# A change to a kernel

A Trainium2 kernel in raw Bass. Each change is traced through the code before it is run; then its result is given, and at the end why.

## The inputs

The reference program's inputs, by name, type and shape:

~~~text
x: float32 [4, 48, 256, 256]
L0_conv_w_hidden: float32 [288, 48, 1, 1]
L0_conv_b_hidden: float32 [288]
L0_conv_w_dw: float32 [288, 1, 3, 3]
L0_conv_b_dw: float32 [288]
L0_conv_gamma: float32 [96]
L0_conv_beta: float32 [96]
L0_conv_w_out: float32 [48, 96, 1, 1]
L0_conv_b_out: float32 [48]
L1_conv_w_in: float32 [288, 48]
L1_conv_w_dw: float32 [288, 1, 3, 3]
L1_conv_fft_mask: float32 [288, 1, 1, 8, 5]
L1_conv_w_out: float32 [48, 144]
L2_conv_w1_off: float32 [48, 48, 3, 3]
L2_conv_b1_off: float32 [48]
L2_conv_w2_off: float32 [4, 48, 1, 1]
L2_conv_b2_off: float32 [4]
L2_conv_w1_mod: float32 [48, 48, 3, 3]
L2_conv_b1_mod: float32 [48]
L2_conv_w2_mod: float32 [48, 48, 1, 1]
L2_conv_b2_mod: float32 [48]
L3_conv_w_in: float32 [192, 48]
L3_conv_w_dw: float32 [192, 1, 3, 3]
L3_conv_fft_w: float32 [48, 1, 1, 8, 5]
L3_conv_w_out: float32 [48, 96]
~~~

## The kernel

This version passes the check below. Parts that the changes do not touch are left out, as marked.

~~~python
import concourse.bass as bass
from concourse import mybir
from contextlib import ExitStack
import numpy as np
F32 = mybir.dt.float32
F32R = mybir.dt.float32r
I32 = mybir.dt.int32
ALU = mybir.AluOpType
ACT = mybir.ActivationFunctionType
AX = mybir.AxisListType
ds = bass.ds
C = 48
CP = C + 1
W = 256
WP = W + 2
GROUPS = 16
PATCH = 8
SROWS = 8
QROWS = 2
QPX = QROWS * W
NQ = SROWS // QROWS
NT = SROWS * W // 128
# ... lines 23 to 29 left out
    rows = [(c, 1, None) for c in range(CP)] + [(c, 0, None) for c in range(CP)]
# ... lines 31 to 43 left out
    for p, (c, _, _) in enumerate(stack_planes()):
# ... lines 45 to 48 left out
    rows = np.array([dy for _, dy, _ in stack_planes()])
# ... lines 50 to 105 left out
    at, where = 0, {}
# ... lines 107 to 116 left out
def allocators(nc, ctx, tag):
    def sb(name, shape, dt=F32):
        return ctx.enter_context(nc.sbuf_tensor(f"{tag}_{name}", shape, dt))
    def pb(name, shape=(128, 512)):
        return ctx.enter_context(nc.psum_tensor(f"{tag}_{name}", list(shape), F32))
    return sb, pb
def semaphores(env, tag, names):
    keys = [("all" if n == "turn" else tag, n) for n in names]
    for k in keys:
        if k not in env.sems:
            env.sems[k] = env.ctx.enter_context(env.nc.semaphore("_".join(k)))
    return [env.sems[k] for k in keys]
def planes(t, b, c0, cn, row, rows, col=0, cols=WP):
    return t[ds(b, 1), c0:c0 + cn, ds(row, rows), col:col + cols].rearrange("a c y x -> (a c) y x")
def shifted(t, b, c0, cn, row, dx):
    flat = t[ds(b, 1), c0:c0 + cn, :, :].rearrange("a c y x -> (a c) (y x)")
    return flat[:, ds(row * WP + dx, SROWS * WP)].rearrange("p (y x) -> p y x", x=WP)
def load_stack(eng, src, b, y, stack, rest, sem):
    for dx in range(3):
        for c, n in ((0, 16), (16, REST - 16)):
            eng.dma_start(rest[dx * REST + c:dx * REST + c + n, :, :], shifted(src, b, LOWC + c, n, y + 2, dx)).then_inc(sem, 16)
    for at, dy in ((0, 1), (CP, 0)):
# ... lines 139 to 147 left out
    for dx in range(3):
        for lo, hi, dy in ((0, CP, 1), (CP, 2 * CP, 0), (2 * CP, 128, 2)):
# ... lines 150 to 152 left out
    nc, B = env.nc, len(images)
# ... lines 154 to 157 left out
    env.fold_calls, env.fold_images = calls + 1, done + B
    with ExitStack() as ctx:
        sb, pb = allocators(nc, ctx, f"f{tag}{b0}")
# ... lines 161 to 205 left out
def credit(eng, *sems, n=1):
    for s in sems:
        eng.sem_inc(s, n * CREDIT)
def conv_pass(pe, out, ws, wr, xs, xr, q, lo, hi):
    r0 = QROWS * q
    for dx in range(3):
# ... lines 212 to 214 left out
        mm = pe.matmul(out, wr[i][0:NREST, lo:hi], xr[j][0:NREST, r0:r0 + QROWS, 0:W], start=False, stop=(i, j) == HALVES[-1])
    return mm
HALVES = ((0, 0), (0, 1), (1, 0))
# ... lines 218 to 223 left out
    for dx in range(3):
# ... lines 225 to 227 left out
    nc, S = env.nc, env.S
    with ExitStack() as ctx:
        sb, pb = allocators(nc, ctx, "st")
# ... lines 231 to 250 left out
def layer0(env, src, dst, p, b, boxes=None):
    nc, B, S = env.nc, env.B, env.S
    U = S // 2
    C2, C6 = 2 * C, 6 * C
    with ExitStack() as ctx:
        sb, pb = allocators(nc, ctx, f"a{b}")
# ... lines 257 to 277 left out
        p_f = [pb("p_f0"), pb("p_f1")]
        p_o, p_c, p_v, p_y = pb("p_o"), pb("p_c"), pb("p_v"), pb("p_y")
        (weights_loaded, fold_ready, folded, w_ready, loaded0, loaded1,
# ... lines 281 to 283 left out
         upper_done, lower_done) = semaphores(env, "a", [
# ... lines 285 to 287 left out
             "t1_ready", "t2_ready", "v_ready", "t3_ready", "y_ready", "res_ready", "stats_done",
             "turn", "cleared", "x_loaded0", "x_loaded1", "stored0", "stored1", "upper_done", "lower_done"])
# ... lines 290 to 295 stand in the diff
            for k in range(8):
                step(0, k, n0 + k, True, k >= 1, k >= 2, k >= 3)
# ... lines 298 to 307 left out
        with nc.Block() as block:
# ... lines 309 to 361 left out
            def _(pe):
# ... lines 363 to 367 left out
                def begin(n0):
                    pe.wait_ge(res_ready, n0)
                    pe.wait_ge(fold_ready, (b + 1) * 2)
                    pe.matmul(p_v[:, 0:C6], fold[:, 0:128], wh[:], start=True, stop=True).then_inc(folded, 1)
                    pe.matmul(p_y[0:NREST, 0:C6], fold[:, 128:NSTK], wh[:], start=True, stop=True).then_inc(folded, 1)
                    pe.wait_ge(w_ready, (b + 1) * 9)
                def conv_qk(k, n, half):
# ... lines 375 to 381 left out
                    for t in range(2):
                        dst_ = bank[:, t * 2 * C2:(t + 1) * 2 * C2]
                        for dx in range(3):
# ... lines 385 to 392 stand in the diff
                            pe.wait_ge(prod_ready, 2 * n - 1)
                        for i in range(2):
                            m = pe.matmul(banks[i][0:NPROD, 0:4 * C2], env.c("products")[64 * h:64 * h + 64, :],
                                          qk[k % 2][64 * h:64 * h + 64, :, i * C2:(i + 1) * C2], start=True, stop=True)
                        m.then_inc(f_ready, 1)
                def step(u, k, n, front, back, back2, back3):
# ... lines 399 to 421 left out
                    if back:
# ... lines 423 to 429 left out
                        conv_pass(pe, p_v[0:C2, :], ws, we, xs[(k - 1) % 2], xe[(k - 1) % 2], 0, 0, C2).then_inc(v_ready, 1)
                        pe.wait_ge(sq_ready, n)
                        pe.wait_ge(res_ready, n - 1)
                        for t in range(4):
# ... lines 434 to 440 stand in the diff
                            m = pe.matmul(p_o[0:C2, 128 * t:128 * t + 128], rs[:, t:t + 1].broadcast_to([128, C2]), env.c("ident"), start=True, stop=True)
# ... lines 442 to 444 left out
            def _(act):
# ... lines 446 to 451 stand in the diff
                        act.wait_ge(qk_ready, 2 * n + half + 1)
                        act.wait_ge(f_ready, 2 * (n - 1))
                        act.activation(qk[k % 2][:, 2 * half:2 * half + 2, :].rearrange("p t c -> p (t c)"),
                                       p_qk[half][:, 0:4 * C2], ACT.Copy).then_inc(qk_copied, 1)
# ... lines 456 to 467 left out
                    if back:
# ... lines 469 to 473 left out
                        act.activation(sd[:], p_y[:, 0:4], ACT.Sqrt, bias=env.eps[:, 0:1]).then_inc(sd_ready, 1)
                    if front:
                        for h in range(2):
                            act.wait_ge(f_ready, 2 * n + h + 1)
# ... lines 478 to 483 stand in the diff
                        act.activation(rb[:], p_o[0:C2, :], ACT.Copy).then_inc(rb_ready, 1)
# ... lines 485 to 489 left out
            def _(dve):
# ... lines 491 to 514 left out
                def step(u, k, n, front, back, back2, back3):
                    if back2:
# ... lines 517 to 522 left out
                        dve.scalar_tensor_tensor(out=rows, in0=p_y[0:CP, :].rearrange("p (y x) -> p y x", x=W), scalar=bo[:, 0:1],
                                                 in1=rows, op0=ALU.add, op1=ALU.add).then_inc(res_ready, 1)
                        dve.wait_ge(res_ready, n - 1)
                        q = n - n_first - 2
# ... lines 527 to 532 stand in the diff
                        dve.reciprocal(rs[:], sd[:]).then_inc(rs_ready, 1)
                    if front:
                        for h in range(2):
                            bank = p_f[1] if h == 0 else p_qk[1]
# ... lines 537 to 548 left out
                    if front:
                        dve.wait_ge(upper_done, 2 * n + 2)
                        dve.wait_ge(v_ready, n - 1)
# ... lines 552 to 569 stand in the diff
        x, xr, out = sb("x", [CP, SROWS, WP]), sb("xr", [CP, SROWS, WP]), sb("out", [CP, SROWS, WP])
        win, w = sb("win", [CP, NC]), sb("w", [CP, NC])
        fold = sb("fold", [CP, 128])
        dwc = sb("dwc", [112, 3, 9])
        diag = sb("diag", [112, sum(PE_TAPS), 112])
        mask40, mask = sb("mask40", [40, NC]), sb("mask", [128, NC])
        wo1, wo2 = sb("wo1", [96, CP]), sb("wo2", [112, CP])
# ... lines 577 to 587 stand in the diff
        (weights_loaded, zeroed, diag_ready, mask_mm, mask_ready, fold_ready, folded, w_ready,
         x_loaded, xt_ready, xr_loaded, in_ready, in_copied, f_ready, masked, inv_ready, z_ready, z_copied,
         zrow_ready, conv_ready, chain, acc_ready, gelu_ready, mul_ready, y_ready, res_ready,
         stats_done, out_free, stored, cleared, turn) = semaphores(env, "b", [
             "weights_loaded", "zeroed", "diag_ready", "mask_mm", "mask_ready", "fold_ready", "folded",
# ... lines 593 to 609 stand in the diff
                for t, v in ((win[:], p["win"]), (mask40[:], p["mask"]), (wo1[:], p["wo"][0:96, :]), (wo2[HI, :], p["wo"][96:144, :])):
                    sp.dma_start(t, v).then_inc(weights_loaded, 16)
                for g in range(3):
# ... lines 613 to 623 stand in the diff
                start(pool, out_free, 1)
                with pool.Fori(0, S1) as s:
                    pool.wait_ge(res_ready, (b * S1 + s + 2) * NQ)
# ... lines 627 to 632 left out
                    pool.sem_inc(out_free, 1)
                pool.dma_start(dst[b, :, 0, :], src[b, :, 0, :]).then_inc(cleared, 16)
                pool.dma_start(dst[b, :, H + 1:H + 9, :], src[b, :, H + 1:H + 9, :]).then_inc(cleared, 16)
# ... lines 636 to 669 stand in the diff
                            pe.wait_ge(in_copied, n * NT + t)
                            pe.matmul(p_in[:, 0:NC], xt[:, t, :], w[:], start=True, stop=True).then_inc(in_ready, 1)
# ... lines 672 to 675 left out
                        if front and 2 <= t < NT + 2:
                            k = t - 2
                            pe.wait_ge(masked, n * NT + k + 1)
                            if k % 4 == 0:
                                pe.wait_ge(z_copied, n * 12 + 3 * (k // 4))
                            for g in range(3):
# ... lines 682 to 739 stand in the diff
                                          ALU.mult).then_inc(diag_ready, 1)
                dve.wait_ge(mask_mm, b + 1)
# ... lines 742 to 801 stand in the diff
    R2 = 2 * C
    with ExitStack() as ctx:
        sb, pb = allocators(nc, ctx, f"i{b}")
# ... lines 805 to 808 left out
        acc = [sb(f"acc{i}", [128, 2, SROWS + 1, R2]) for i in range(2)]
# ... lines 810 to 817 left out
        CHAIN = 2 * (SROWS - 2)
# ... lines 819 to 821 left out
        def pipeline(eng, begin, step):
            n0, l0 = b * S + 2, b * (S // 2)
            begin(n0, l0 + 1)
            step(n0, 0, l0 + 1, True, True)
            with eng.Fori(0, S // 2 - 1) as u:
                step(n0 + u * 2 + 1, 1, l0 + u + 1, False, True)
                step(n0 + u * 2 + 2, 0, l0 + u + 2, False, True)
            step(n0 + S - 1, 1, l0 + S // 2, False, False)
# ... lines 830 to 862 left out
                def begin(n0, load):
                    pe.wait_ge(fold_ready, (b + 1) * 2)
                    pe.matmul(p_n[:, 0:CP], fold[:], env.c("ident")[0:CP, 0:CP], start=True, stop=True).then_inc(turned, 1)
                    pe.wait_ge(norm_ready, b + 1)
                    tokens(n0, 0, load)
# ... lines 868 to 894 left out
                def step(n, par, load, first, more):
                    if more:
                        halves(n + 1, 1 - par)
# ... lines 898 to 909 left out
                def begin(n0, load):
                    dve.wait_ge(p_ready, n0 * 4)
                    make_fold(dve, env, "c", b, fold[:], 128, fold_ready, b * 2)
                    dve.wait_ge(turned, b + 1)
                    dve.tensor_copy(norm[:], p_n[0:CP, 0:CP]).then_inc(norm_ready, 1)
                    halves(n0, 0)
# ... lines 916 to 941 left out
class Spill:
    def __init__(self, env):
        U = env.S // 2
        self.idx = env.nc.dram_tensor("spill_idx", [env.B, U, 128, 2 * NT * 4], I32, kind="Internal").ap()
        self.wt = env.nc.dram_tensor("spill_wt", [env.B, U, 128, 2 * NT * 16], F32, kind="Internal").ap()
        self.rec = env.nc.dram_tensor("spill_rec", [env.B, U, 128, 2 * NT * C], F32, kind="Internal").ap()
def layer2_front(env, src, p, spill, b):
    nc, S, H = env.nc, env.S, env.H
    U = S // 2
    TRAIN, MINP = 128.0, 2.0
    NS = 4 + C
    HT = NT // 2
    N2 = 2 * NT
    with ExitStack() as ctx:
        sb, pb = allocators(nc, ctx, f"c{b}")
# ... lines 957 to 969 left out
        pos, base = sb("pos", [128, N2, 2, 2]), sb("base", [128, N2, 2, 2])
# ... lines 971 to 973 left out
        at = sb("at", [128, N2, 2, 2])
        idxf = sb("idxf", [128, N2, 2, 2])
        idx = [sb(f"idx{i}", [128, N2 * 4], I32) for i in range(2)]
        wt = [sb(f"wt{i}", [128, N2, 4, 2, 2]) for i in range(2)]
# ... lines 978 to 988 left out
        def pipeline(eng, begin, step):
            n0, l0 = b * S + 2, b * U
            begin(n0)
            step(0, n0, 0, l0 + 1, True)
            step(0, n0 + 1, 1, l0 + 1, False)
            with eng.Fori(1, U) as u:
                step(u, n0 + u * 2, 0, l0 + u + 1, False)
                step(u, n0 + u * 2 + 1, 1, l0 + u + 1, False)
# ... lines 997 to 1035 left out
                def begin(n0):
                    pe.wait_ge(fold_ready, (b + 1) * 8)
                    for dx in range(3):
                        for k, dy in enumerate((1, 0, 2)):
                            mm = pe.matmul(p_g[0][:, 96 * dx:96 * dx + 96], folds[:, k, :], w1[:, 3 * dy + dx, :], start=(k == 0), stop=(k == 2))
                    mm.then_inc(folded, 1)
                    for dx in range(3):
                        mm = pe.matmul(p_g[1][0:NREST, 0:96], foldr[:, dx, :], w1[:, 6 + dx, :], start=(dx == 0), stop=(dx == 2))
                    mm.then_inc(folded, 1)
                    pe.wait_ge(w_ready, (b + 1) * 2)
# ... lines 1046 to 1053 left out
                def step(u, n, par, load, first):
                    pe.wait_ge(loaded[par], load * STACK_LOAD)
                    for q in range(NQ):
                        pe.wait_ge(gelu_ready, n * NQ + q - 1)
                        conv_full(pe, p_g[q % 2][0:96, :], wst, wrs, stack[par], rest[par], q, 0, 96).then_inc(conv_ready, 1)
                        if q:
                            second(n, par, q - 1)
                        elif not first:
                            second(n - 1, 1 - par, NQ - 1)
# ... lines 1063 to 1067 left out
                def step(u, n, par, load, first):
                    for q in range(NQ):
                        act.wait_ge(conv_ready, n * NQ + q + 1)
                        act.wait_ge(second_done, n * NQ + q - 1)
                        act.activation(act1[q % 2][:], p_g[q % 2][0:96, :], ACT.Gelu).then_inc(gelu_ready, 1)
# ... lines 1073 to 1081 left out
                def begin(n0):
                    make_fold(dve, env, "c", b, fold[:], NSTK, fold_ready, b * 8)
                    dve.wait_ge(fold_ready, b * 8 + 2)
                    for k in range(3):
                        dve.tensor_tensor(folds[:, k, :], fold[:, 0:128], env.c("block")[:, 128 * k:128 * k + 128], ALU.mult).then_inc(fold_ready, 1)
                        dve.tensor_tensor(foldr[:, k, :], fold[:, 128:NSTK], env.c("rblock")[:, NREST * k:NREST * k + NREST], ALU.mult).then_inc(fold_ready, 1)
                    dve.wait_ge(folded, 2 * (b + 1))
                    dve.tensor_copy(wst[:].rearrange("p d o -> p (d o)"), p_g[0][:, 0:288]).then_inc(w_ready, 1)
                    dve.tensor_copy(wrs[:], p_g[1][0:NREST, 0:96]).then_inc(w_ready, 1)
# ... lines 1091 to 1137 left out
                def take(n, par):
                    for h in range(2):
                        dve.wait_ge(second_done, n * NQ + 2 * h + 2)
                        at_ = NT * par + HT * h
                        dve.tensor_tensor(sub[:, at_:at_ + HT, :], p_s[par][h][:, 0:HT * NS].rearrange("p (t c) -> p t c", c=NS),
                                          b2[:].unsqueeze(1).broadcast_to([128, HT, NS]), ALU.add).then_inc(s_copied, 1)
# ... lines 1144 to 1156 left out
class Boxes:
    NB = 4
    def __init__(self, env, ctx, src, dst, table, spill, b):
        self.env, self.src, self.dst, self.spill, self.b = env, src, dst, spill, b
        self.flat = table.rearrange("x y c -> (x y c)").rearrange("(n o) -> n o", o=1)
        sb, _ = allocators(env.nc, ctx, f"e{b}")
# ... lines 1163 to 1165 left out
        self.wt = [sb(f"wt{i}", [128, NT * 16]) for i in range(2)]
        self.rec = [sb(f"rec{i}", [128, NT, C]) for i in range(2)]
        self.out = [sb(f"out{i}", [CP, SROWS, WP]) for i in range(2)]
# ... lines 1169 to 1177 stand in the diff
        self.n0 = b * (4 * env.S) + CREDIT
        self.U = env.S // 2
# ... lines 1180 to 1212 left out
    def gather(self, pool, lo, hi):
        with pool.Fori(lo // 2, hi // 2) as v:
            for i in range(2):
                pool.wait_ge(self.idx_loaded[i], (self.b * (self.U // 2) + v + 1) * 16)
                for k in range(8):
# ... lines 1218 to 1220 left out
                    for t in range(4):
                        for j in range(4):
                            at = (k * 4 + t) * 4 + j
                            pool.indirect_dma_start(out=self.got[k % 4][:, t, j * REC:(j + 1) * REC], out_offset=None, in_=self.flat,
                                                    in_offset=bass.IndirectOffsetOnAxis(ap=self.idx[i][:, at:at + 1], axis=0)
                                                    ).then_inc(self.gathered[k % 4][t // 2], 16)
# ... lines 1227 to 1255 stand in the diff
    def turn(self, pe, n, k, bank):
        pe.wait_ge(self.v_ready, n + 1)
        for t in range(4):
            mm = pe.matmul(bank[0:CP, 128 * t:128 * t + 128], self.val[k % 2][:, t, :], self.env.c("ident"), start=True, stop=True)
# ... lines 1260 to 1267 left out
        rows = self.out[i][:, QROWS * q:QROWS * (q + 1), 1:1 + W]
# ... lines 1269 to 1271 left out
def layer3(env, src, dst, p, b, boxes=None, half=0):
    nc, S = env.nc, env.S
    U = S // 2
    HID = 96
    NO = 2 * HID
    SLOTS = 8
    HT = NT // 2
    with ExitStack() as ctx:
        sb, pb = allocators(nc, ctx, f"d{b}")
# ... lines 1281 to 1292 left out
        g1 = [sb(f"g1{i}", [HID, QPX]) for i in range(2)]
# ... lines 1294 to 1307 left out
        loaded, x_loaded, stored = [loaded0, loaded1], [x_loaded0, x_loaded1], [stored0, stored1]
        first = b * S + 2
# ... lines 1310 to 1312 left out
        def pipeline(eng, begin, step):
            begin(first)
            for r in range(4):
                step(0, r, first + r, True, r > 0, True)
            if S > 8:
                with eng.Fori(1, S // 4 - 1) as v:
                    for r in range(4):
                        step(v, r, first + v * 4 + r, True, True, True)
            for r in range(4):
                step(S // 4 - 1, r, first + S - 4 + r, True, True, r < 3)
            step(S // 4, 0, first + S, False, True, False)
        def unit(v, r, j):
            return boxes.n0 + half * (4 * U) + v * 8 + (2 * r + j), 2 * r + j, v + half * (U // 2)
        with nc.Block() as block:
# ... lines 1327 to 1379 left out
                def begin(n0):
                    pe.wait_ge(fold_ready, (b + 1) * 2)
                    pe.matmul(p_1[0][:, 0:NO], fold[:, 0:128], win[:], start=True, stop=True).then_inc(folded, 1)
                    pe.matmul(p_2[0][0:NREST, 0:NO], fold[:, 128:NSTK], win[:], start=True, stop=True).then_inc(folded, 1)
                    pe.wait_ge(w_ready, (b + 1) * 8)
# ... lines 1385 to 1432 left out
                def begin(n0):
                    act.wait_ge(loaded0, (b * U + 1) * STACK_LOAD)
                    take_upper(0, n0 * NQ, 0)
# ... lines 1436 to 1456 left out
            def _(dve):
# ... lines 1458 to 1486 left out
                def step(v, r, n, front, back, more):
# ... lines 1488 to 1494 left out
                    def residual(h, j):
# ... lines 1496 to 1499 left out
                        rows = out[1 - k][:, :, c0:c0 + 64].rearrange("p y (t x) -> p t y x", x=16)
                        dve.tensor_tensor(rows, p_c[j][0:CP, :].rearrange("p (t y x) -> p t y x", y=SROWS, x=16), rows, ALU.add).then_inc(res_ready, 1)
                    for i in range(SLOTS):
                        if boxes and back and i == 0:
                            for j in range(2):
                                at, place, pair = unit(v, (r - 1) % 4, j)
# ... lines 1506 to 1512 stand in the diff
                            if i >= 4:
# ... lines 1514 to 1529 left out
def build(nc, where, xp, cst, out, **w):
    B, H = xp.shape[0], xp.shape[2] - 10
    env = Env()
    env.nc, env.B, env.S, env.H = nc, B, H // SROWS, H
    with ExitStack() as ctx:
        env.ctx = ctx
        const = ctx.enter_context(nc.sbuf_tensor("const", [128, cst.shape[1]], F32))
        env.sems, env.fold_calls, env.fold_images = {}, 0, 0
        env.box_stats = (env.S + 1) * SROWS
        env.stats = ctx.enter_context(nc.sbuf_tensor("stats", [CP, env.box_stats + env.S * NQ, 6], F32))
        env.norm = {t: [ctx.enter_context(nc.sbuf_tensor(f"{n}_{t}", [CP, B], F32)) for n in ("r", "nmr")] for t in "abcd"}
        env.eps = ctx.enter_context(nc.sbuf_tensor("eps", [128, 1], F32))
# ... lines 1542 to 1544 left out
        env.c = c
# ... lines 1546 to 1587 left out
def kernel(x, **inputs):
# ... lines 1589 to 1595 left out
    B, _, H, _ = x.shape
# ... lines 1597 to 1645 left out
~~~

## The check

Each version is built for the chip and then run in the instruction-level simulator with its race detector on. The run must end, and the outputs must be finite and agree with the reference within bounds. A version can fail by a data race, a semaphore race, a deadlock, NaN or inf, wrong values, a read of memory that it has not written, or a refusal by the build. The simulator fills memory that was never written with NaN and refuses most reads of bytes that still belong to an earlier tile. The race detector takes semaphore waits and drains, with what follows from them, as order. Queue order serves between TensorE's matmuls and transposes, except in the row-tile case below; on another engine it does not order a compute instruction's write after an earlier compute instruction's read, whatever the distance. It also counts as data races, when nothing orders them, two engines on one PSUM bank and 32-partition quadrant, reads included; two matmuls from different row tiles of one tiling mode into one bank and quadrant; and two Pool instructions in which different Q7 cores both read or both write the same 16 partitions, the cores being counted from each operand's start partition. A wait on an engine's compute instruction covers its earlier compute instructions. Most reads of SBUF or PSUM bytes last written under another tensor's name are refused, padding included.

## Change 1, to the kernel above

~~~diff
--- before.py
+++ after.py
@@ -290,6 +290,7 @@
         loaded, stored, x_loaded = [loaded0, loaded1], [stored0, stored1], [x_loaded0, x_loaded1]
         NLOAD = 6 + 12
         n_first = b * (4 * S) + CREDIT
+        spare = p_f[0][:, 4 * C2:4 * C2 + 64]
         def pipeline(eng, begin, step):
             n0 = b * (4 * S) + CREDIT
             begin(n0)
@@ -385,8 +386,10 @@
                             pe.matmul(dst_, st[:, row, dx + 128 * t:dx + 128 * t + 128], wst[:, dx, 0:2 * C2], start=(dx == 0), stop=False)
                         m = pe.matmul(dst_, rt[:, row, 128 * t:128 * t + 128], wrs[:, 0:2 * C2], start=False, stop=True)
                     m.then_inc(qk_ready, 1)
-                def transforms(n, k):
+                def transforms(n, k, back2):
                     pe.wait_ge(qk_copied, 2 * (n + 1))
+                    if boxes and back2:
+                        pe.wait_ge(boxes.weighted, n - 2 - 4 * S + 1)
                     for h in range(2):
                         banks = p_f if h == 0 else p_qk
                         if h == 0:
@@ -434,7 +437,7 @@
                             m = pe.matmul(p_y[:, t:t + 1], sq[:, 128 * t:128 * t + 128], env.c("mean96"), start=True, stop=True)
                         m.then_inc(var_ready, 1)
                     if front:
-                        transforms(n, k)
+                        transforms(n, k, back2)
                     if back:
                         pe.wait_ge(rs_ready, n)
                         for t in range(4):
@@ -446,6 +449,8 @@
                 if b == 0:
                     credit(act, o_copied, sq_ready, sd_ready, rb_ready, t2_ready)
                     credit(act, qk_copied, qh_copied, upper_done, n=2)
+                if boxes:
+                    boxes.weigh_credit(act)
                 act.wait_ge(weights_loaded, 16 * NLOAD * (b + 1))
                 def step(u, k, n, front, back, back2, back3):
                     def copy_qk(half):
@@ -478,6 +483,8 @@
                             act.wait_ge(prod_ready, 2 * n + h - 1)
                             bank = p_f[0] if h == 0 else p_qk[0]
                             act.activation(qh[:, h, :, :].rearrange("p t c -> p (t c)"), bank[0:NPROD, 0:4 * C2], ACT.Copy).then_inc(qh_copied, 1)
+                    if boxes and back:
+                        boxes.weigh(act, u if 1 <= k < 8 else u - 1, (k - 1) % 8, n - 1 - 4 * S, spare)
                     if back:
                         act.wait_ge(b_ready, n)
                         act.wait_ge(t1_ready, n - 1)
@@ -527,6 +534,8 @@
                         dve.bn_stats(env.stats[:, ds(q, 1), :].rearrange("p e k -> p (e k)"), rows).then_inc(stats_done, 1)
                     if boxes and back3:
                         boxes.residual(dve, (k - 3) % 8, n - 3 - 4 * S, p_c, u)
+                    if boxes and back2:
+                        boxes.blend(dve, u if 2 <= k < 8 else u - 1, (k - 2) % 8, n - 2 - 4 * S, spare)
                     if back:
                         dve.wait_ge(sd_ready, n)
                         dve.wait_ge(b_ready, n - 1)
@@ -552,18 +561,27 @@
                         r0 = QROWS * (k % 4)
                         lower(dve, xs[k % 2][1][:], stack[k // 4][:, r0:r0 + QROWS, :], xs[k % 2][0][:], lower_done)
                         lower(dve, xe[k % 2][1][:], rest[k // 4][:, r0:r0 + QROWS, 0:W], xe[k % 2][0][:], lower_done)
-                    if boxes and back2:
-                        boxes.blend(dve, u if 2 <= k < 8 else u - 1, (k - 2) % 8, n - 2 - 4 * S)
                 pipeline(dve, begin, step)
 def layer1(env, src, dst, p, b):
-    nc, B, S, H = env.nc, env.B, env.S, env.H
+    nc, S, H = env.nc, env.S, env.H
     S1 = S + 1
     NC = 304
+    PX = SROWS * W
     LO, M = (0, 96, 192), (96, 96, 112)
-    PE_TAPS = (4, 4, 3)
-    SLOTS = 20
-    CHAIN = NQ * sum(9 - t - 1 for t in PE_TAPS)
+    PE_TAPS = (3, 3, 2)
+    ORDER = (0, 2, 1)
+    SLOTS = 19
+    LINKS = [9 - PE_TAPS[g] - 1 for g in ORDER]
+    CHAIN = sum(LINKS)
     HI = slice(64, 112)
+    firsts = [(g, q) for g in ORDER for q in range(NQ)]
+    taps = [(i, k) for i, (g, q) in enumerate(firsts) for k in range(PE_TAPS[g])]
+    tap_slot = [j // 2 if j < 28 else 14 + j - 28 for j in range(len(taps))]
+    assert len(taps) == 32
+    take_slot = [1 + max(s for (j, _), s in zip(taps, tap_slot) if j == i) for i in range(len(firsts))]
+    link_slot = [6 + j for j in range(CHAIN)]
+    LATE = 16
+    assert link_slot[0] >= take_slot[3] and link_slot[LINKS[0]] >= take_slot[7] and link_slot[sum(LINKS[:2])] >= LATE
     with ExitStack() as ctx:
         sb, pb = allocators(nc, ctx, f"b{b}")
         xt = sb("xt", [CP, NT, 128])
@@ -577,11 +595,8 @@
         ys = [sb(f"ys{i}", [128, NC]) for i in range(2)]
         ym = [sb(f"ym{i}", [128, NC]) for i in range(2)]
         z = [[sb(f"z{i}{g}", [112, SROWS + 2, WP]) for g in range(3)] for i in range(2)]
-        zero = sb("zero", [112, 2, WP])
-        acc = [[sb(f"acc{i}{g}", [112, QPX]) for g in range(3)] for i in range(2)]
-        ga, gc = sb("ga", [96, QPX]), sb("gc", [112, QPX])
-        g1 = [sb(f"g1{i}", [96, QPX]) for i in range(2)]
-        g2 = [sb(f"g2{i}", [112, QPX]) for i in range(2)]
+        acc = [sb(f"acc{g}", [112, PX]) for g in range(3)]
+        ga, gc = sb("ga", [96, PX]), sb("gc", [112, PX])
         p_in, p_f, p_y = pb("p_in"), pb("p_f"), pb("p_y")
         p_z = [pb(f"p_z{g}") for g in range(3)]
         p_conv = [pb(f"p_conv{i}") for i in range(2)]
@@ -593,17 +608,20 @@
              "w_ready", "x_loaded", "xt_ready", "xr_loaded", "in_ready", "in_copied", "f_ready", "masked",
              "inv_ready", "z_ready", "z_copied", "zrow_ready", "conv_ready", "chain", "acc_ready",
              "gelu_ready", "mul_ready", "y_ready", "res_ready", "stats_done", "out_free", "stored", "cleared", "turn"])
+        first = b * S1 + 2
         def start(eng, sem, per_strip):
             if b == 0:
                 eng.sem_inc(sem, 2 * per_strip)
         def pipeline(eng, begin, step):
-            n0 = b * S1 + 2
-            begin(n0)
-            step(n0, 0, True, True, False)
-            with eng.Fori(0, S // 2) as u:
-                step(n0 + u * 2 + 1, 1, False, True, True)
-                step(n0 + u * 2 + 2, 0, False, True, True)
-            step(n0 + S1, 1, False, False, True)
+            begin(first)
+            step(first, 0, True, False, False, True)
+            step(first + 1, 1, True, True, False, True)
+            with eng.Fori(1, S // 2) as u:
+                step(first + u * 2, 0, True, True, True, True)
+                step(first + u * 2 + 1, 1, True, True, True, True)
+            step(first + S, 0, True, True, True, False)
+            step(first + S + 1, 1, False, True, True, False)
+            step(first + S + 2, 0, False, False, True, False)
         with nc.Block() as block:
             @block.sync
             def _(sp):
@@ -613,11 +631,11 @@
                     sp.dma_start(dwc[0:M[g], g, :], p["dw"][LO[g]:LO[g] + M[g], :]).then_inc(weights_loaded, 16)
                 with sp.Fori(0, S1) as s:
                     sp.wait_ge(xt_ready, b * S1 + s + 2)
+                    sp.sem_inc(turn, 1)
                     sp.dma_start(x[:], planes(src, b, 0, CP, s * SROWS + 1, SROWS)).then_inc(x_loaded, 16)
             @block.gpsimd
             def _(pool):
                 pool.memset(out[:], 0.0).then_inc(zeroed, 1)
-                pool.memset(zero[:], 0.0).then_inc(zeroed, 1)
                 for i in range(2):
                     for g in range(3):
                         pool.memset(z[i][g][:], 0.0).then_inc(zeroed, 1)
@@ -636,34 +654,35 @@
                 pool.wait_ge(cleared, 32 * (b + 1))
             @block.tensor
             def _(pe):
-                for sem, k in ((in_ready, NT), (f_ready, NT), (inv_ready, NT), (z_ready, 4), (conv_ready, 12), (y_ready, NQ)):
+                for sem, k in ((in_ready, NT), (f_ready, NT), (inv_ready, NT), (conv_ready, 12), (y_ready, NQ)):
                     start(pe, sem, k)
                 pe.wait_ge(weights_loaded, 16 * 7 * (b + 1))
                 pe.matmul(p_f[:, 0:NC], env.c("maskmap"), mask40[:], start=True, stop=True).then_inc(mask_mm, 1)
                 pe.wait_ge(mask_ready, b + 1)
                 pe.wait_ge(diag_ready, sum(PE_TAPS) * (b + 1))
                 def begin(n0):
-                    pe.wait_ge(res_ready, n0 * NQ)
                     pe.wait_ge(fold_ready, (b + 1) * 2)
                     pe.matmul(p_y[:, 0:NC], fold[:], win[:], start=True, stop=True).then_inc(folded, 1)
                     pe.wait_ge(w_ready, b + 1)
-                def step(n, par, first, front, back):
-                    m = n - 1
+                def step(n, par, front, mid, end, more):
+                    m, l = n - 1, n - 2
                     for t in range(SLOTS):
-                        if back and t < NT and t % 4 < 3:
-                            q, g = t // 4, t % 4
-                            i = 3 * q + g
-                            if t == 0:
-                                pe.wait_ge(z_copied, n * 12)
-                                pe.wait_ge(zrow_ready, n * 3)
-                            pe.wait_ge(acc_ready, m * 12 + i - 1)
-                            base = sum(PE_TAPS[:g])
-                            for k in range(PE_TAPS[g]):
+                        if mid:
+                            for (i, k), s in zip(taps, tap_slot):
+                                if s != t:
+                                    continue
+                                g, q = firsts[i]
+                                if i == k == 0:
+                                    pe.wait_ge(z_copied, n * 12)
+                                    pe.wait_ge(zrow_ready, n * 3)
+                                if k == 0:
+                                    pe.wait_ge(acc_ready, m * 12 + i - 1)
                                 dy, dx = divmod(k, 3)
-                                mm = pe.matmul(p_conv[i % 2][0:M[g], :], diag[0:M[g], base + k, 0:M[g]],
+                                mm = pe.matmul(p_conv[i % 2][0:M[g], :], diag[0:M[g], sum(PE_TAPS[:g]) + k, 0:M[g]],
                                                z[1 - par][g][0:M[g], QROWS * q + dy:QROWS * (q + 1) + dy, dx:dx + W],
                                                start=(k == 0), stop=(k == PE_TAPS[g] - 1))
-                            mm.then_inc(conv_ready, 1)
+                                if k == PE_TAPS[g] - 1:
+                                    mm.then_inc(conv_ready, 1)
                         if front and t < NT:
                             if t == 0:
                                 pe.wait_ge(xt_ready, n + 1)
@@ -682,58 +701,61 @@
                                 mm = pe.matmul(p_z[g][0:M[g], k % 4 * 128:k % 4 * 128 + 128], ym[k % 2][:, LO[g]:LO[g] + M[g]],
                                                env.c("idft"), start=True, stop=True)
                             mm.then_inc(inv_ready, 1)
-                        if back and t >= 6 and (t - 6) % 4 == 0:
-                            q = (t - 6) // 4
-                            pe.wait_ge(mul_ready, m * 8 + 2 * q + 2)
-                            pe.wait_ge(res_ready, m * NQ + q)
-                            pe.matmul(p_y[0:CP, :], wo1[:], g1[q % 2][:], start=True, stop=False)
-                            pe.matmul(p_y[0:CP, :], wo2[HI, :], g2[q % 2][HI, :], start=False, stop=True).then_inc(y_ready, 1)
+                        if end and 7 <= t < 11:
+                            q = t - 7
+                            pe.wait_ge(mul_ready, l * 2 + 2)
+                            pe.wait_ge(res_ready, l * NQ + q)
+                            pe.matmul(p_y[0:CP, :], wo1[:], ga[:, QPX * q:QPX * (q + 1)], start=True, stop=False)
+                            pe.matmul(p_y[0:CP, :], wo2[HI, :], gc[HI, QPX * q:QPX * (q + 1)], start=False, stop=True).then_inc(y_ready, 1)
                 pipeline(pe, begin, step)
             @block.scalar
             def _(act):
-                for sem, k in ((xt_ready, 1), (in_copied, NT), (z_copied, 12), (zrow_ready, 3), (gelu_ready, 8)):
+                for sem, k in ((xt_ready, 1), (in_copied, NT), (z_copied, 12), (zrow_ready, 3), (gelu_ready, 2)):
                     start(act, sem, k)
-                act.wait_ge(zeroed, 8 * (b + 1))
-                def step(n, par, first, front, back):
-                    m = n - 1
+                act.wait_ge(zeroed, 7 * (b + 1))
+                def turn_x(n):
+                    act.wait_ge(x_loaded, (n - 1) * 16)
+                    act.wait_ge(in_ready, n * NT)
+                    act.activation(xt[:].rearrange("p t (y x) -> p t y x", x=16),
+                                   x[:, :, 1:1 + W].rearrange("p y (t x) -> p t y x", x=16), ACT.Copy).then_inc(xt_ready, 1)
+                def step(n, par, front, mid, end, more):
+                    m, l = n - 1, n - 2
                     for t in range(SLOTS):
-                        if front and t == 0:
-                            act.wait_ge(x_loaded, (n - 1) * 16)
-                            act.wait_ge(in_ready, n * NT)
-                            act.activation(xt[:].rearrange("p t (y x) -> p t y x", x=16),
-                                           x[:, :, 1:1 + W].rearrange("p y (t x) -> p t y x", x=16), ACT.Copy).then_inc(xt_ready, 1)
-                            act.wait_ge(acc_ready, (n - 1) * 12)
-                            act.wait_ge(z_copied, n * 12)
-                            for g in range(3):
-                                rows = zero[0:M[g], :, :] if first else z[1 - par][g][0:M[g], SROWS:SROWS + 2, :]
-                                act.activation(z[par][g][0:M[g], 0:2, :], rows, ACT.Copy).then_inc(zrow_ready, 1)
                         if front and t < NT:
                             act.wait_ge(in_ready, n * NT + t + 1)
                             act.wait_ge(f_ready, n * NT + t - 1)
                             act.activation(ys[t % 2][:], p_in[:, 0:NC], ACT.Copy).then_inc(in_copied, 1)
+                        if end and t == 2:
+                            act.wait_ge(chain, l * CHAIN + sum(LINKS[:2]))
+                            act.wait_ge(y_ready, l * NQ)
+                            act.activation(gc[HI, :], acc[2][0:48, :], ACT.Gelu).then_inc(gelu_ready, 1)
+                        if front and t == 6:
+                            act.wait_ge(chain, m * CHAIN)
+                            act.wait_ge(z_copied, n * 12)
+                            for g in range(3):
+                                if not mid:
+                                    act.activation(z[par][g][0:M[g], 0:2, :], z[1 - par][g][0:M[g], 0:2, :], ACT.Copy).then_inc(zrow_ready, 1)
+                                else:
+                                    act.activation(z[par][g][0:M[g], 0:2, :], z[1 - par][g][0:M[g], SROWS:SROWS + 2, :], ACT.Copy).then_inc(zrow_ready, 1)
                         if front and t >= 6 and (t - 6) % 4 == 0:
                             j = (t - 6) // 4
                             act.wait_ge(inv_ready, n * NT + 4 * j + 4)
                             for g in range(3):
                                 act.activation(z[par][g][0:M[g], 2:2 + SROWS, 1 + 64 * j:65 + 64 * j].rearrange("p y (t x) -> p t y x", x=16),
                                                p_z[g][0:M[g], :].rearrange("p (t y x) -> p t y x", y=SROWS, x=16), ACT.Copy).then_inc(z_copied, 1)
-                        if back and 2 <= t < NT + 2 and t % 4 == 2:
-                            q = t // 4
-                            act.wait_ge(acc_ready, m * 12 + 3 * q + 1)
-                            act.wait_ge(mul_ready, m * 8 + 2 * q - 1)
-                            act.activation(ga[:], acc[q % 2][0][0:96, :], ACT.Gelu).then_inc(gelu_ready, 1)
-                        if back and t >= 4 and t % 4 == 0 and t <= NT:
-                            q = t // 4 - 1
-                            act.wait_ge(acc_ready, m * 12 + 3 * q + 3)
-                            act.wait_ge(mul_ready, m * 8 + 2 * q)
-                            act.activation(gc[HI, :], acc[q % 2][2][0:48, :], ACT.Gelu).then_inc(gelu_ready, 1)
-                pipeline(act, lambda n0: None, step)
+                        if mid and t == 12:
+                            act.wait_ge(chain, m * CHAIN + LINKS[0])
+                            act.wait_ge(y_ready, m * NQ)
+                            act.activation(ga[:], acc[0][0:96, :], ACT.Gelu).then_inc(gelu_ready, 1)
+                        if more and t == 16:
+                            turn_x(n + 1)
+                pipeline(act, turn_x, step)
             @block.vector
             def _(dve):
-                for sem, k in ((masked, NT), (chain, CHAIN), (acc_ready, 12), (mul_ready, 8), (res_ready, NQ), (stats_done, 8)):
+                for sem, k in ((masked, NT), (chain, CHAIN), (acc_ready, 12), (mul_ready, 2), (res_ready, NQ)):
                     start(dve, sem, k)
                 dve.wait_ge(weights_loaded, 16 * 7 * (b + 1))
-                dve.wait_ge(zeroed, 8 * (b + 1))
+                dve.wait_ge(zeroed, 7 * (b + 1))
                 for g in range(3):
                     for k in range(PE_TAPS[g]):
                         dve.tensor_scalar(diag[0:M[g], sum(PE_TAPS[:g]) + k, 0:M[g]], env.c("ident")[0:M[g], 0:M[g]], dwc[0:M[g], g, k:k + 1], None,
@@ -742,60 +764,70 @@
                 dve.tensor_copy(mask[:], p_f[:, 0:NC]).then_inc(mask_ready, 1)
                 dve.wait_ge(mask_ready, b + 1)
                 def begin(n0):
-                    dve.wait_ge(y_ready, n0 * NQ)
                     make_fold(dve, env, "b", b, fold[:], 128, fold_ready, b * 2)
                     dve.wait_ge(folded, b + 1)
                     dve.tensor_copy(w[:], p_y[0:CP, 0:NC]).then_inc(w_ready, 1)
-                def step(n, par, first, front, back):
-                    m = n - 1
-                    links = 0
+                def tap(g, k, q, rows, zt, a, more):
+                    dy, dx = divmod(k, 3)
+                    return dve.scalar_tensor_tensor(out=a, in0=zt[0:M[g], QROWS * q + dy:QROWS * q + rows + dy, dx:dx + W],
+                                                    scalar=dwc[0:M[g], g, k:k + 1], in1=more, op0=ALU.mult, op1=ALU.add)
+                def take(m, zt, i):
+                    g, q = firsts[i]
+                    dve.wait_ge(conv_ready, m * 12 + i + 1)
+                    if q == 0 and g != 1:
+                        dve.wait_ge(gelu_ready, (m - 1) * 2 + (1 if g == 0 else 2))
+                    a = acc[g][0:M[g], QPX * q:QPX * (q + 1)].rearrange("p (y x) -> p y x", x=W)
+                    tap(g, PE_TAPS[g], q, QROWS, zt[g], a, p_conv[i % 2][0:M[g], :].rearrange("p (y x) -> p y x", x=W)).then_inc(acc_ready, 1)
+                def link(m, zt, j):
+                    at = 0 if j < LINKS[0] else 1 if j < LINKS[0] + LINKS[1] else 2
+                    k = j - sum(LINKS[:at])
+                    g = ORDER[at]
+                    if k == 0:
+                        dve.wait_ge(acc_ready, m * 12 + 4 * at + 4)
+                    else:
+                        dve.wait_ge(chain, m * CHAIN + j)
+                    a = acc[g][0:M[g], :].rearrange("p (y x) -> p y x", x=W)
+                    tap(g, PE_TAPS[g] + 1 + k, 0, SROWS, zt[g], a, a).then_inc(chain, 1)
+                def step(n, par, front, mid, end, more):
+                    m, l = n - 1, n - 2
                     for t in range(SLOTS):
                         if front and 1 <= t <= NT:
                             k = t - 1
                             dve.wait_ge(f_ready, n * NT + k + 1)
                             dve.wait_ge(inv_ready, n * NT + k - 1)
                             dve.tensor_tensor(ym[k % 2][:], p_f[:, 0:NC], mask[:], ALU.mult).then_inc(masked, 1)
-                        if back and t < NT and t % 4 < 3:
-                            q, g = t // 4, t % 4
-                            i = 3 * q + g
-                            dve.wait_ge(conv_ready, m * 12 + i + 1)
-                            dve.wait_ge(gelu_ready, m * 8 + 2 * (q - 1))
-                            a = acc[q % 2][g][0:M[g], :].rearrange("p (y x) -> p y x", x=W)
-                            for k in range(PE_TAPS[g], 9):
-                                dy, dx = divmod(k, 3)
-                                if k > PE_TAPS[g]:
-                                    dve.wait_ge(chain, m * CHAIN + links)
-                                more = p_conv[i % 2][0:M[g], :].rearrange("p (y x) -> p y x", x=W) if k == PE_TAPS[g] else a
-                                ins = dve.scalar_tensor_tensor(out=a, in0=z[1 - par][g][0:M[g], QROWS * q + dy:QROWS * (q + 1) + dy, dx:dx + W],
-                                                               scalar=dwc[0:M[g], g, k:k + 1], in1=more, op0=ALU.mult, op1=ALU.add)
-                                if k < 8:
-                                    ins.then_inc(chain, 1)
-                                    links += 1
-                            ins.then_inc(acc_ready, 1)
-                        if back and t < NT and t % 4 == 3:
-                            q = t // 4
-                            dve.wait_ge(gelu_ready, m * 8 + 2 * q + 1)
-                            dve.wait_ge(acc_ready, m * 12 + 3 * q + 2)
-                            dve.wait_ge(y_ready, m * NQ + q - 1)
-                            dve.tensor_tensor(g1[q % 2][:], ga[:], acc[q % 2][1][0:96, :], ALU.mult).then_inc(mul_ready, 1)
-                        if back and t >= 5 and (t - 5) % 4 == 0 and t < NT + 3:
-                            q = (t - 5) // 4
-                            dve.wait_ge(gelu_ready, m * 8 + 2 * q + 2)
-                            dve.wait_ge(acc_ready, m * 12 + 3 * q + 3)
-                            dve.tensor_tensor(g2[q % 2][HI, :], gc[HI, :], acc[q % 2][2][HI, :], ALU.mult).then_inc(mul_ready, 1)
-                        if back and t >= 7 and (t - 7) % 4 == 0:
-                            q = (t - 7) // 4
-                            dve.wait_ge(y_ready, m * NQ + q + 1)
-                            if q == 0:
-                                dve.wait_ge(xr_loaded, (m - 1) * 16)
-                                dve.wait_ge(out_free, m)
-                            rows = out[:, QROWS * q:QROWS * (q + 1), 1:1 + W]
-                            dve.tensor_tensor(rows, p_y[0:CP, :].rearrange("p (y x) -> p y x", x=W),
-                                              xr[:, QROWS * q:QROWS * (q + 1), 1:1 + W], ALU.add).then_inc(res_ready, 1)
-                            dve.wait_ge(res_ready, m * NQ + q + 1)
-                            for r in range(QROWS):
-                                dve.bn_stats(env.stats[:, ds((m - 2 - b * S1) * SROWS + QROWS * q + r, 1), :].rearrange("p e k -> p (e k)"),
-                                             out[:, QROWS * q + r, 1:1 + W]).then_inc(stats_done, 1)
+                        if mid:
+                            for i, s in enumerate(take_slot):
+                                if s == t:
+                                    take(m, z[1 - par], i)
+                            for j, s in enumerate(link_slot):
+                                if s == t and s < LATE:
+                                    link(m, z[1 - par], j)
+                        if end:
+                            for j, s in enumerate(link_slot):
+                                if s == t + LATE:
+                                    link(l, z[par], j)
+                            if t == 4:
+                                dve.wait_ge(gelu_ready, l * 2 + 2)
+                                dve.wait_ge(chain, l * CHAIN + sum(LINKS[:2]))
+                                dve.tensor_tensor(gc[HI, :], gc[HI, :], acc[2][HI, :], ALU.mult).then_inc(mul_ready, 1)
+                            if t == 5:
+                                dve.wait_ge(gelu_ready, l * 2 + 1)
+                                dve.wait_ge(chain, (l + 1) * CHAIN)
+                                dve.tensor_tensor(ga[:], ga[:], acc[1][0:96, :], ALU.mult).then_inc(mul_ready, 1)
+                            if 8 <= t < 12:
+                                q = t - 8
+                                dve.wait_ge(y_ready, l * NQ + q + 1)
+                                if q == 0:
+                                    dve.wait_ge(xr_loaded, (l - 1) * 16)
+                                    dve.wait_ge(out_free, l)
+                                rows = out[:, QROWS * q:QROWS * (q + 1), 1:1 + W]
+                                dve.tensor_tensor(rows, p_y[0:CP, :].rearrange("p (y x) -> p y x", x=W),
+                                                  xr[:, QROWS * q:QROWS * (q + 1), 1:1 + W], ALU.add).then_inc(res_ready, 1)
+                                dve.wait_ge(res_ready, l * NQ + q + 1)
+                                for r in range(QROWS):
+                                    dve.bn_stats(env.stats[:, ds((l - first) * SROWS + QROWS * q + r, 1), :].rearrange("p e k -> p (e k)"),
+                                                 out[:, QROWS * q + r, 1:1 + W]).then_inc(stats_done, 1)
                 pipeline(dve, begin, step)
 def integral(env, src, table, b):
     nc, B, S, H = env.nc, env.B, env.S, env.H
@@ -1169,9 +1201,9 @@
         self.box = sb("box", [128, 4, C])
         self.val = [sb(f"val{i}", [128, 4, CP]) for i in range(2)]
         (self.halved, self.used, self.v_ready, self.y_ready, self.res_ready, self.stats_done, self.turn_sem, self.cleared,
-         aux0, aux1, x0, x1, s0, s1, idx0, idx1) = semaphores(env, "e", [
+         aux0, aux1, x0, x1, s0, s1, idx0, idx1, self.weighted, self.wt_copied) = semaphores(env, "e", [
              "halved", "used", "v_ready", "y_ready", "res_ready", "stats_done", "turn", "cleared",
-             "aux_loaded0", "aux_loaded1", "x_loaded0", "x_loaded1", "stored0", "stored1", "idx_loaded0", "idx_loaded1"])
+             "aux_loaded0", "aux_loaded1", "x_loaded0", "x_loaded1", "stored0", "stored1", "idx_loaded0", "idx_loaded1", "weighted", "wt_copied"])
         self.aux_loaded, self.x_loaded, self.stored, self.idx_loaded = [aux0, aux1], [x0, x1], [s0, s1], [idx0, idx1]
         sems = semaphores(env, "e", [f"gathered{i}" for i in range(2 * self.NB)])
         self.gathered = [sems[2 * i:2 * i + 2] for i in range(self.NB)]
@@ -1227,29 +1259,45 @@
     def clear(self, dve):
         if self.b == 0:
             credit(dve, self.used, self.v_ready, self.res_ready, self.stats_done)
-            credit(dve, self.halved, n=4)
+            credit(dve, self.weighted)
+            credit(dve, self.halved, n=3)
         for t in self.val:
             dve.memset(t[:], 0.0).then_inc(self.cleared, 1)
         for o in self.out:
             dve.memset(o[0:1, :, :], 0.0).then_inc(self.cleared, 1)
         dve.wait_ge(self.cleared, 4 * (self.b + 1))
-    def blend(self, dve, u, k, n):
+    def weigh(self, act, u, k, n, bank):
+        i, q = k // 4, k % 4
+        if q == 0:
+            act.wait_ge(self.aux_loaded[i], (self.b * self.U + u + 1) * 32)
+        act.wait_ge(self.weighted, n)
+        act.activation(bank, self.wt[i][:, 64 * q:64 * q + 64], ACT.Copy).then_inc(self.wt_copied, 1)
+    def blend(self, dve, u, k, n, bank):
         i, q = k // 4, k % 4
         got, n4 = self.got[q], n * 4
         for h in range(2):
             dve.wait_ge(self.gathered[q][h], (self.b * self.env.S + u * 2 + i + 1) * 128)
         if q == 0:
             dve.wait_ge(self.aux_loaded[i], (self.b * self.U + u + 1) * 32)
+        if bank is None:
+            bank = self.wt[i][:, 64 * q:64 * q + 64]
+        else:
+            dve.wait_ge(self.wt_copied, n + 1)
         flat = got[:].rearrange("p t (k c) -> p (t k) c", c=C)
-        dve.tensor_tensor(flat, flat, self.wt[i][:, 64 * q:64 * q + 64].unsqueeze(2).broadcast_to([128, 64, C]), ALU.mult).then_inc(self.halved, 1)
+        dve.tensor_tensor(flat, flat, bank.unsqueeze(2).broadcast_to([128, 64, C]), ALU.mult).then_inc(self.weighted, 1)
+        dve.wait_ge(self.weighted, n + 1)
         for j, half in enumerate((8 * C, 4 * C, 2 * C)):
-            dve.wait_ge(self.halved, n4 + j + 1)
+            if j:
+                dve.wait_ge(self.halved, n * 3 + j)
             dve.tensor_tensor(got[:, :, 0:half], got[:, :, 0:half], got[:, :, half:2 * half], ALU.add).then_inc(self.halved, 1)
-        dve.wait_ge(self.halved, n4 + 4)
+        dve.wait_ge(self.halved, n * 3 + 3)
         dve.tensor_tensor(self.box[:], got[:, :, 0:C], got[:, :, C:2 * C], ALU.add).then_inc(self.used, 1)
         dve.wait_ge(self.used, n + 1)
         dve.wait_ge(self.y_ready, n - 1)
         dve.tensor_tensor(self.val[k % 2][:, :, 1:CP], self.box[:], self.rec[i][:, 4 * q:4 * q + 4, :], ALU.mult).then_inc(self.v_ready, 1)
+    def weigh_credit(self, act):
+        if self.b == 0:
+            credit(act, self.wt_copied)
     def first_credit(self, pe):
         if self.b == 0:
             credit(pe, self.y_ready)
@@ -1506,7 +1554,7 @@
                                 boxes.residual(dve, place, unit(v, r, j)[0] - 2, p_c[j], pair)
                         if boxes and front and i in (1, 5):
                             at, place, pair = unit(v, r, i // 4)
-                            boxes.blend(dve, pair, place, at)
+                            boxes.blend(dve, pair, place, at, None)
                         if back:
                             if i in (2, 4):
                                 scale(i // 2 - 1)
~~~

### Trace

1. Hunks in order.
- layer0: `spare` = columns 384..448 of `p_f[0]`. `transforms` gains a wait on `boxes.weighted`. ACT gains `weigh_credit` and `weigh` after the `qh` copies. DVE `blend` moves up to before `if back` and reads `spare`.
- layer1 setup: taps (3,3,2), group order 0,2,1, `SLOTS` 19, `CHAIN` 16. `zero`, `g1`, `g2` go; `acc`, `ga`, `gc` cover a whole strip.
- layer1 pipeline: front, mid, end stages. SP gains `sem_inc(turn, 1)`; `zeroed` is 7; `start` credits change; PE, ACT and DVE steps are rewritten.
- Boxes: semaphores `weighted` and `wt_copied`, `halved` 3 per unit. layer3 passes `None`.

2. `spare` bytes: C2 = 96, so 4*C2 + 64 = 448 ≤ 512, F32. ACT may write 4-byte PSUM. The multiply has one PSUM input (`bank`) and one SBUF input, which is legal. `weigh` writes under the `p_f[0]` name before `blend` reads, held by `wait_ge(self.wt_copied, n + 1)`.

3. Bank `p_f[0]`, middle step n. DVE blends unit n-2 and raises `weighted` to n-1-4S. PE waits for exactly that (`n - 2 - 4 * S + 1`), writes, and raises `f_ready`. ACT reads `p_f[0]` after `f_ready`, then `weigh` waits `weighted` ≥ n-1-4S and writes `spare`. The PE of step n+1 waits n-4S, which needs that copy consumed. All three engines are ordered. First trip: the first `weigh` is at the second step, after the `qh` read; `back2` is true one step later, so PE is held. Without `front`, ACT and DVE still alternate by the two semaphores.

4. Does the new PE wait close a cycle with `boxes.residual`, which precedes `blend` on DVE and needs the PE's `turn`? The `turn` line is left out. If it followed the `rs_ready` wait it would already hang, as DVE gives `rs_ready` after that residual; between `transforms(n, k, back2)` and `pe.wait_ge(rs_ready, n)` the printed text leaves no room. So it is ahead of `transforms`. From ACT, DVE step n up to `blend` needs only the `weigh` of step n-1. No cycle.

5. Counts in Boxes: `weighted` and `wt_copied` are credited CREDIT, `halved` 3*CREDIT, matching n, n+1 and n*3+j. The first halving waits `weighted` ≥ n+1. `wt[i]` is read by ACT before `wt_copied`, hence before `used` and `v_ready`. The loader's wait is left out; its old last reader was `rec`, at `v_ready`. Gather's reuse wait is also left out.

6. layer1 tables. Taps 12+8+12 = 32. Take slots: 2,3,5,6 / 7,8,9,10 / 12,13,15,18. Links j sit at slots 6..21; asserts hold: 6≥6, 11≥10, 17≥16. Links 10..15 run at t = 0..5 of the next step. Order on DVE is j = 10..15 of l, then 0..9 of m, so `chain` = m*16+j is exact; base credit 32 = 2*16.

7. Strips: fronts run first, first+1, pairs to first+S-1, first+S: S+1 in all. Mids and ends follow by one and two. Parities alternate. `end` uses `z[par]`, right for n-2.

8. `z[par]` overwrite: ACT at t = 6 waits `chain` ≥ m*16, meaning all links of l, which follow all takes and so the convolutions. At first+1 that wait is met by credit; is ACT's write of `z[1]` rows 0:2 ordered after its own read of them at step first? `act.wait_ge(z_copied, n * 12)` = 36 covers copies issued after that read. Ordered. The read itself sees Pool's memset, behind `zeroed` 7 = 1+6.

9. `acc` reuse. acc[0]: take waits gelu (m-1)*2+1, the count after the ga gelu of l. acc[2]: take at t = 7 waits gelu l*2+2. Yet the DVE multiply at t = 4 also reads acc[2], and queue order does not order DVE's write after it. At t = 5 the link j=15 is issued after that multiply, and `dve.wait_ge(chain, (l + 1) * CHAIN)` waits on it, covering the read. acc[1]: multiply at t = 5, overwritten at t = 12; link 0 at t = 6 waits `acc_ready` of take 3, issued after the multiply. Covered.

10. `ga` and `gc`: PE reads after `mul_ready` l*2+2. ACT rewrites `ga` at t = 12 after `y_ready` m*4 and `gc` at t = 2 after l*4. For first = 2 these are 8, the credit. Gelu order is gc(l), ga(m): counts 2l+2, 2m+1. Exact.

11. `p_conv`: group i starts after take i-2. Group 4 starts in slot 6, take 2 is in slot 5; group 10 slot 13, take 8 slot 12; group 11 slot 15, take 9 slot 13. Groups 0 and 1 wait on takes 10 and 11 of the previous step. `p_y`: `res_ready` l*4+q guards each write.

12. Cycles: PE slot 6 waits `z_copied` of ACT slot 6, which waits DVE slot 5, fed by PE slot 5; the slot-6 input matmul precedes the wait. PE slot 10 waits residual 2 at DVE slot 10, needing `f` k=9 (written earlier in PE slot 10) and y 2 at slot 9. `turn_x` at t = 16 needs in_ready (n+1)*16, given at PE slot 15. The last `z` copy at t = 18 fits 19 slots. No cycle.

13. Removed waits: `res_ready` and `y_ready` at `begin`. The mask matmul and weight DMAs already start a block without such waits; the first y write still follows `w_ready`. `stats_done` credit is gone and no printed line waits on it. `out` rewrite follows later `chain` waits covering `bn_stats`. `turn` is shared; its users are left out.

14. Space in layer1: acc 24576 + ga/gc 16384 + z 61920 + x/xr/out 24768 + xt 8192 + others about 14300 ≈ 150 KB, before constants and stats. PSUM stays at 8 banks. Roomy.

15. Weighing: no fault is found in the printed lines. The riskiest access is the take at t = 7 into acc[2], closed by `dve.wait_ge(chain, (l + 1) * CHAIN)`; next is `spare`, closed by the `weighted` wait in `transforms`. Residual risk lies in left-out waits on `stats_done` and in the left-out users of `turn`. The forecast is a pass.

Verdict before the run: it passes the check (chance of passing: 82 in 100).

### Result

The version passed the check.

## Why change 1 passed

A near version failed with a data race:

~~~text
PsumBankConflict: PSUM bank conflict (core 0): Activation WRITE(a1_p_f0) and the earlier DVE READ(a1_p_f0) both use PSUM bank 2, partitions 0-31, and nothing orders them: the earlier instruction is DVE instruction #7069 and engine Activation is only synchronized with DVE instructions through #7067.
Prior Instruction I-14616 : DVE TensorTensor wait:S[e_wt_copied]>=135 out=[dt.float32@e0_got2_set:[[3072, 128], [1, 3072]]] in=[dt.float32@e0_got2_set:[[3072, 128], [1, 3072]], dt.float32@a1_p_f0_set+384:[[512, 128], [1, 64], [0, 48]]] op=AluOpType.mult  update:S[e_weighted]++1
[cut]
~~~

From that version to this one:

~~~diff
--- before.py
+++ after.py
@@ -1271,5 +1271,5 @@
         if q == 0:
             act.wait_ge(self.aux_loaded[i], (self.b * self.U + u + 1) * 32)
-        act.wait_ge(self.weighted, n - 1)
+        act.wait_ge(self.weighted, n)
         act.activation(bank, self.wt[i][:, 64 * q:64 * q + 64], ACT.Copy).then_inc(self.wt_copied, 1)
     def blend(self, dve, u, k, n, bank):
~~~

The tightest new sharing is `spare`, columns 384 to 448 of `p_f[0]`. PE writes that bank, ACT reads it and writes the weights into it, and DVE reads them in `blend`. The message states the deciding rule: two engines on one PSUM bank and quadrant need an order. The Trainium skill's PSUM page says the same of the hardware.

DVE's read of unit n raises `weighted` to n+1, so ACT's `act.wait_ge(self.weighted, n)` in `weigh` admits unit n only after the read of unit n-1. The near version waited for n-1, which promises only the read of n-2. Its message shows a DVE multiply behind `wt_copied]>=135`, which is unit 134. The colliding ACT write is likely `weigh` of unit 135.

In steps with `front` and `back2`, the near version was still covered. PE waits `n - 2 - 4 * S + 1`, the very value `weigh` needs. ACT inherits this through `act.wait_ge(f_ready, 2 * n + h + 1)` before its `qh` copies. Without `front` both `transforms` and those copies are skipped, leaving only the wait in `weigh`. The race is therefore likely in the drain step, at the last unit. CREDIT is not printed, so the message does not confirm this.

The trace in hindsight. Step 3 decided it: it counts the `weighted` values correctly and adds "Without `front`, ACT and DVE still alternate by the two semaphores", the case the near version breaks. One statement is false. Step 15 says `spare` is "closed by the `weighted` wait in `transforms`", but `transforms` runs only under `if front:`; in the drain the closing line is `act.wait_ge(self.weighted, n)` in `weigh`.

Recounted and right: take slots 2 to 18, link slots 6 to 21, chain 16, z 61920 bytes. Left-out lines carried the place of `turn` in step 4, the `f` matmul's slot in step 12, and the users of `turn` and waits on `stats_done` in step 13. The pass settles those doubts for the simulator only.

To carry over. When a spare part of a PSUM bank carries data between two engines, check the writer's wait for the previous read in the drain steps too, where guards reached through a third engine under `front` are skipped.
